# A change to a kernel

A Trainium2 kernel in raw Bass. Each change is traced through the code before it is run; then its result is given, and at the end why.

## The inputs

From the reference program:

~~~python
kernel_name = 'mk_seq_preln_d1_jaxref_r4_7b5705'
_drawn_inputs = setup_inputs
def setup_inputs(seed: int=0):
    np.random.seed(seed)
    _w = jnp.asarray
    def _L0_attn_setup():
        import jax, jax.numpy as jnp
        import numpy as np
        D_MODEL = 512
        N_HEADS = 32
        N_KV_HEADS = 8
        D_K = D_MODEL // N_HEADS
        REPS = N_HEADS // N_KV_HEADS
        B, S = (2, 512)
        key = jax.random.key(seed)
        ks = jax.random.split(key, 6)
        sd = 1.0 / np.sqrt(D_MODEL)
        return {'x': jax.random.normal(ks[0], (B, S, D_MODEL), jnp.float32), 'Wq': jax.random.normal(ks[1], (D_MODEL, N_HEADS * D_K), jnp.float32) * sd, 'bq': jnp.zeros((N_HEADS * D_K,), jnp.float32), 'Wk': jax.random.normal(ks[2], (D_MODEL, N_KV_HEADS * D_K), jnp.float32) * sd, 'bk': jnp.zeros((N_KV_HEADS * D_K,), jnp.float32), 'Wv': jax.random.normal(ks[3], (D_MODEL, N_KV_HEADS * D_K), jnp.float32) * sd, 'bv': jnp.zeros((N_KV_HEADS * D_K,), jnp.float32), 'Wo': jax.random.normal(ks[4], (N_HEADS * D_K, D_MODEL), jnp.float32) * sd, 'bo': jnp.zeros((D_MODEL,), jnp.float32)}
    _L0_attn_in = _L0_attn_setup()
    def _L0_ffn_setup():
        import jax, jax.numpy as jnp
        import numpy as np
        NUM_EXPERTS_PER_TOK = 2
        key = jax.random.key(seed)
        k1, k2, k3, k4 = jax.random.split(key, 4)
        B, S, D, O, E = (4, 512, 512, 512, 8)
        x = jax.random.normal(k1, (B, S, D), dtype=jnp.float32)
        gate_w = jax.random.normal(k2, (E, D), dtype=jnp.float32) * (1.0 / np.sqrt(D))
        expert_w = jax.random.normal(k3, (E, O, D), dtype=jnp.float32) * (1.0 / np.sqrt(D))
        expert_b = jax.random.normal(k4, (E, O), dtype=jnp.float32) * 0.01
        return {'x': x, 'gate_w': gate_w, 'expert_w': expert_w, 'expert_b': expert_b}
    _L0_ffn_in = _L0_ffn_setup()
    _d = {'L0_attn_x': _L0_attn_in['x'], 'L0_attn_Wq': _L0_attn_in['Wq'], 'L0_attn_bq': _L0_attn_in['bq'], 'L0_attn_Wk': _L0_attn_in['Wk'], 'L0_attn_bk': _L0_attn_in['bk'], 'L0_attn_Wv': _L0_attn_in['Wv'], 'L0_attn_bv': _L0_attn_in['bv'], 'L0_attn_Wo': _L0_attn_in['Wo'], 'L0_attn_bo': _L0_attn_in['bo'], 'L0_ffn_gate_w': _L0_ffn_in['gate_w'], 'L0_ffn_expert_w': _L0_ffn_in['expert_w'], 'L0_ffn_expert_b': _L0_ffn_in['expert_b']}
    _x0 = _d['L0_attn_x']
    _d['L0_attn_x'] = jax.random.normal(jax.random.fold_in(jax.random.key(seed), 1), (1, 2048, 512), dtype=_x0.dtype)
    del _x0
    return _d
def setup_inputs(seed=0):
    import zlib
    import numpy as np
    out = dict(_drawn_inputs(seed))
    spreads = {'L0_attn_bq': (0.0, 0.312),
     'L0_attn_bk': (0.0, 0.8),
     'L0_attn_bv': (0.0, 0.1),
     'L0_attn_bo': (0.0, 0.1)}
    factors = {'L0_ffn_expert_b': 8.0}
    for name, (base, spread) in spreads.items():
        noise = np.random.default_rng([zlib.crc32(name.encode()), seed]).standard_normal(out[name].shape)
        drawn = base * np.exp(spread * noise) if base else spread * noise
        out[name] = jnp.asarray(drawn.astype(out[name].dtype))
    for name, factor in factors.items():
        out[name] = (out[name] * factor).astype(out[name].dtype)
    return out
~~~

## The kernel

This version passes the check below. Parts that the changes do not touch are left out, as marked.

~~~python
from contextlib import ExitStack
import concourse.bass as bass
from concourse import mybir
ALU = mybir.AluOpType
ACT = mybir.ActivationFunctionType
AX = mybir.AxisListType
F32 = mybir.dt.float32
BF16 = mybir.dt.bfloat16
U32 = mybir.dt.uint32
F32R = mybir.dt.float32r
P = 128
EPS = 1e-5
def preln_attention_moe(nc, x, Wq, bq, Wk, bk, Wv, bv, Wo, bo, gate_w, expert_w, expert_b, out):
    _, T, D = x.shape
    E = gate_w.shape[1]
    KVD = Wk.shape[1]
    DK = 16
    G = KVD // DK
    REP = D // KVD
    KD = D // P
    CH = 512
    NC = T // CH
    TT = CH // P
    NKT = T // P
    NKC = T // CH
    N = G * NC
    SCALE = DK ** -0.5
    Q_PART = [0, 1, 2, 0, 1, 0]
    K_PART = [0, 0, 0, 1, 1, 2]
    NTERM = len(Q_PART)
    CROW = NTERM * DK
    SROW = CROW + 3
    PROJ = [(0, 0)] + [(0, u) for u in range(1, 5)] + [(c, 0) for c in range(1, NC)]
    EARLY = len(PROJ)
    PROJ += [(c, u) for c in range(1, NC) for u in range(1, 5)]
    PROJ_BANK = [u if p < EARLY else [0, 1, 6, 7][u - 1] for p, (c, u) in enumerate(PROJ)]
    SLOTS = 8
    SPLIT, MAX_T = 9, 10
    PRING = 16
    UNITS = NKT * REP
    SBANKS = [0, 1, 7]
    RING = [("score", u) for u in range(UNITS)]
    RING.insert(REP * 2 + 3, ("outputs", 0))
    RING.insert(REP * MAX_T + 4, ("maxima", 0))
    assert len(RING) % len(SBANKS) == 0
    MUNITS = REP * TT * NKC // 2
    AHEAD = MUNITS - 2 * SPLIT
    def maximum_of(i, kt):
        return (i + 1, AHEAD + 2 * kt) if kt < SPLIT else (i + 2, 2 * (kt - SPLIT))
    NS = 2 * T // P + E - 1
    SR = 4
    slots_x = nc.dram_tensor("slots_x", [NS * P, D], F32).ap()
    slots_y = nc.dram_tensor("slots_y", [NS * P, D], F32).ap()
    q_parts = nc.dram_tensor("q_parts", [3, D, T], BF16).ap()
    k_parts = nc.dram_tensor("k_parts", [3, KVD, T], BF16).ap()
    heads_out = nc.dram_tensor("heads_out", [NC, P, TT, G + 1, REP * DK], F32).ap()
    x_t = x.rearrange("a (n p) d -> p (a n) d", p=P)
    out_t = out.rearrange("a (n p) d -> p (a n) d", p=P)
    with ExitStack() as ctx:
        def sb(name, shape, dt=F32):
            return ctx.enter_context(nc.sbuf_tensor(name, shape, dt))
        def sem(name):
            return ctx.enter_context(nc.semaphore(name))
        bank = ctx.enter_context(nc.psum_tensor("bank", [P, 8, CH], F32))
        v_cur = sb("v_cur", [P, NKT, 2 * DK])
        wg_sb = sb("wg_sb", [P, KD, E])
        be_sb = sb("be_sb", [P, D])
        ident = sb("ident", [P, P])
        bq_sb = sb("bq_sb", [P, KD])
        bk_sb = sb("bk_sb", [P, 1])
        bo_sb = sb("bo_sb", [P, D])
        ones = sb("ones", [P, P])
        before = sb("before", [P, P])
        before_tile = sb("before_tile", [P, NKT + 1, E])
        upto = sb("upto", [P, E, E])
        rev = sb("rev", [P, NKT, E])
        steps128 = sb("steps128", [P, E, NKT])
        slot_no = sb("slot_no", [1, NS, E])
# ... lines 79 to 86 left out
        table_warm = sb("table_warm", [P, 2])
        max_kc = sb("max_kc", [P, MUNITS])
        max_q = sb("max_q", [P, REP * TT])
        negmax = sb("negmax", [REP * TT, P])
        shift = sb("shift", [REP * TT, 3, P], BF16)
        o_acc = sb("o_acc", [P, CH])
        o_rec = sb("o_rec", [P, TT, REP, 1])
        o_norm = sb("o_norm", [P, TT, REP, DK])
        gates = sb("gates", [P, NKT, E])
        g_w = sb("g_w", [P, 2, NKT, 1])
        slot_i = sb("slot_i", [P, 2, NKT], U32)
        expert_i = sb("expert_i", [1, NS], U32)
        g_pad = sb("g_pad", [P, 2, P])
        g_padT = sb("g_padT", [P, 2, P])
        def in_turn(*turns):
            made = []
            for turn in turns:
                with ExitStack() as stack:
                    made.append([stack.enter_context(nc.sbuf_tensor(name, shape, dt)) for name, shape, dt in turn])
            return made
        with nc.sbuf_tensor("xT", [P, NC, KD, CH], F32) as xT:
            pass
        with nc.sbuf_tensor("we_raw", [P, E, KD, D], F32) as we_raw:
            pass
        we_lo = sb("we_lo", [P, E, KD, D], F32R)
        ((wo_raw, wo_hi), (wo_lo,), (xn2, logits, logits2, pick, first, second, chosen, top, g_exp, totals, counts,
                                     tiles_of, grid, grid8, slot_f, expert_cmp, expert_f)) = in_turn(
            [("wo_raw", [P, KD, D], F32), ("wo_hi", [P, KD, D], F32R)],
            [("wo_lo", [P, KD, D], F32R)],
            [("xn2", [P, SR, D], F32),
# ... lines 117 to 122 left out
             ("top", [P, 4, NKT, 1], F32),
             ("g_exp", [P, 3, NKT, 1], F32),
             ("totals", [P, P], F32),
             ("counts", [P, E], F32),
# ... lines 127 to 133 left out
        ys = sb("ys", [P, SR, D])
        (arena_q, arena_k, arena_p, v_all), = in_turn(
            [("arena_q", [P, 8192], F32),
             ("arena_k", [P, 8192], F32),
             ("arena_p", [P, 8192], F32),
             ("v_all", [P, NKT, KVD], F32)])
        x2_all = sb("x2_all", [P, NKT, D])
        EA = 4
        (_, xg, xgT, lgT, _, atT_hi, atT_lo, at), (we_hi, x2T_hi, x2T_lo) = in_turn(
            [("we_hi_early", [P, EA, KD, D], F32R),
             ("xg", [P, 2, D], F32), ("xgT", [P, 2, KD, P], F32),
             ("lgT", [E, CH], F32),
             ("spare", [P, 3 * D], F32),
             ("atT_hi", [P, 2, KD, P], F32R), ("atT_lo", [P, 2, KD, P], F32R),
# ... lines 148 to 177 left out
        proj_full = sem("proj_full")
        proj_evac = sem("proj_evac")
        v_full = sem("v_full")
        v_evac = sem("v_evac")
        hi_ready = sem("hi_ready")
        split_step = sem("split_step")
        parts_ready = sem("parts_ready")
        parts_stored = sem("parts_stored")
        step_n = sem("step_n")
# ... lines 187 to 191 left out
        pv_done = sem("pv_done")
        v_ready = sem("v_ready")
        m_full = sem("m_full")
        m_done = sem("m_done")
        maxq_ready = sem("maxq_ready")
        mT_full = sem("mT_full")
# ... lines 198 to 233 left out
        gd_ready = sem("gd_ready")
        ge_ready = sem("ge_ready")
        chosen_ready = sem("chosen_ready")
        tot_full = sem("tot_full")
# ... lines 238 to 250 left out
        y_evac = sem("y_evac")
        ys_dma = [sem(f"ys_dma{b}") for b in range(SR)]
        yt_dma = [sem(f"yt_dma{b}") for b in range(SR)]
        sum1 = sem("sum1")
        sum2 = sem("sum2")
        out_dma = sem("out_dma")
        sp_passed = sem("sp_passed")
        dve_passed = sem("dve_passed")
        def ring_bank(entry):
            return SBANKS[RING.index(entry) % len(SBANKS)]
        B_OUT, B_MAX = ring_bank(("outputs", 0)), ring_bank(("maxima", 0))
        block = ctx.enter_context(nc.Block())
        @block.gpsimd
        def _(pool):
            pool.memset(ident[:, :], 0.0).then_inc(pool_step, 1)
            pool.wait_ge(pool_step, 1)
            pool.affine_select(out=ident[:, :], in_=ident[:, :], compare_op=ALU.not_equal, fill=1.0,
                               base=0, pattern=[[-1, P]], channel_multiplier=1).then_inc(ident_ready, 1)
            pool.memset(ones[:, :], 1.0).then_inc(pool_step, 1)
            pool.memset(before[:, :], 1.0).then_inc(pool_step, 1)
            pool.memset(upto[:, :, :], 1.0).then_inc(pool_step, 1)
            pool.wait_ge(pool_step, 4)
            pool.affine_select(out=before[:, :], in_=before[:, :], compare_op=ALU.is_gt, fill=0.0,
                               base=0, pattern=[[1, P]], channel_multiplier=-1).then_inc(pool_step, 1)
            pool.affine_select(out=upto[:, :, :], in_=upto[:, :, :], compare_op=ALU.is_ge, fill=0.0,
                               base=0, pattern=[[1, E], [-1, E]], channel_multiplier=0).then_inc(pool_step, 1)
            pool.iota(rev[:, :, :], [[0, NKT], [-1, E]], base=E, channel_multiplier=0,
                      allow_small_or_imprecise_dtypes=True).then_inc(pool_step, 1)
            pool.iota(steps128[:, :, :], [[0, E], [P, NKT]], base=0, channel_multiplier=0,
                      allow_small_or_imprecise_dtypes=True).then_inc(pool_step, 1)
            pool.iota(slot_no[:, :, :], [[1, NS], [0, E]], base=0, channel_multiplier=0,
                      allow_small_or_imprecise_dtypes=True).then_inc(pool_step, 1)
            pool.wait_ge(eye_ready, 1)
            pool.affine_select(out=before_tile[:, :, :], in_=before_tile[:, :, :], compare_op=ALU.is_gt, fill=0.0,
                               base=0, pattern=[[E, NKT + 1], [0, E]], channel_multiplier=-1).then_inc(pool_step, 1)
            pool.dma_start(wo_raw[:, :, :], Wo.rearrange("(k p) n -> p k n", p=P)).then_inc(wo_dma, 16)
            pool.wait_ge(pool_step, 10)
            pool.wait_ge(ident_ready, 1)
            pool.memset(k_st[CROW:SROW, 0, :], 1.0).then_inc(ones_ready, 1)
            pool.wait_ge(ones_ready, 1)
            for p, (c, u) in enumerate(PROJ):
                pool.wait_ge(hi_ready, p + 1)
                pool.tensor_tensor(qf[:, u, :], qf[:, u, :], parts[:, u, 0, :], ALU.subtract).then_inc(split_step, 1)
                pool.wait_ge(split_step, 2 * p + 1)
                pool.tensor_copy(parts[:, u, 1, :], qf[:, u, :]).then_inc(split_step, 1)
                pool.wait_ge(split_step, 2 * p + 2)
                pool.tensor_tensor(parts[:, u, 2, :], qf[:, u, :], parts[:, u, 1, :], ALU.subtract).then_inc(parts_ready, 1)
            def place_values(g):
                pool.tensor_copy(v_cur[:, :, 0:DK], v_all[:, :, bass.ds(g * DK, DK)]).then_inc(v_ready, 1)
            pool.wait_ge(parts_ready, len(PROJ))
            pool.wait_ge(v_evac, NC)
            place_values(0)
            pool.wait_ge(parts_stored, 16 * len(PROJ))
            pool.wait_ge(v_ready, 1)
            pool.memset(k_st[CROW:SROW, 1:G, :], 1.0).then_inc(ones_ready, 1)
            pool.wait_ge(consts, 4)
            for z in range(NS):
                pool.dma_start(slots_x[z * P:(z + 1) * P, :], be_sb[:, :]).then_inc(zero_dma, 16)
            pool.wait_ge(zero_dma, 16 * NS)
            pool.dma_start(be_sb[0:E, :], expert_b).then_inc(wc_dma, 16)
            pool.dma_start(bo_sb[:, :], bo.partition_broadcast(P)).then_inc(wc_dma, 16)
            pool.dma_start(wg_sb[:, :, :], gate_w.rearrange("(k p) n -> p k n", p=P)).then_inc(wc_dma, 16)
            pool.wait_ge(proj_full, len(PROJ))
            for e in range(E):
                pool.dma_start(we_raw[:, e, :, :],
                               expert_w[e].rearrange("(k p) n -> p k n", p=P)).then_inc(wc_dma, 16)
            pool.wait_ge(ones_ready, 2)
            with pool.Fori(1, G) as g:
                pool.wait_ge(pv_done, PRING // REP + NKT * NC * g)
                place_values(g)
            pool.wait_ge(wc_dma, 16 * (3 + E))
            pool.wait_ge(s_full, UNITS * N)
            for c in range(NC):
                pool.dma_start(x2_all[:, c * TT:(c + 1) * TT, :], x_t[:, c * TT:(c + 1) * TT, :]).then_inc(xr_dma, 16)
                pool.wait_ge(xr_dma, 16 * (c + 1))
                for t in range(TT):
                    tile = x2_all[:, c * TT + t, :]
                    pool.tensor_tensor(tile, tile, bo_sb[:, :], ALU.add).then_inc(xb_ready, 1)
            pool.wait_ge(slots_ready, 1)
            for n in range(NKT):
                pool.wait_ge(xn2_ready, n + 1)
                for a in range(2):
                    pool.indirect_dma_start(slots_x, bass.IndirectOffsetOnAxis(ap=slot_i[:, a, n:n + 1], axis=0),
                                            xn2[:, n % SR, :], None).then_inc(sc_dma[n % SR], 16)
            for b in range(SR):
                pool.wait_ge(ys_dma[b], 16 * (len(range(b, NS, SR)) + 1))
            pool.wait_ge(xt_evac, 2 + NS)
            for n in range(NKT):
                pool.wait_ge(sum2, n + 1)
                for a, buf in enumerate((xs, ys)):
                    pool.indirect_dma_start(buf[:, n % SR, :], None, slots_y,
                                            bass.IndirectOffsetOnAxis(ap=slot_i[:, a, n:n + 1],
                                                                      axis=0)).then_inc(yt_dma[n % SR], 16)
        @block.sync
        def _(sp):
# ... lines 346 to 356 left out
            def wait_first(s, value):
                sp.wait_ge(s, value)
                sp.sem_inc(sp_passed, 1)
            def store_parts(p):
                c, u = PROJ[p]
                sp.wait_ge(parts_ready, p + 1)
                dst = k_parts if u == 0 else q_parts[:, (u - 1) * P:u * P, :]
                sp.dma_start(dst[:, :, c * CH:(c + 1) * CH].rearrange("a p s -> p a s"),
                             parts[:, u, :, :]).then_inc(parts_stored, 16)
            def load_keys(groups, done):
                for t in range(NTERM):
                    src = k_parts[K_PART[t]].rearrange("(g d) s -> d g s", d=DK)
                    sp.dma_start(k_st[t * DK:(t + 1) * DK, groups, :], src[:, groups, :]).then_inc(done, 16)
            def load_queries(j):
                g, qc, slot = j // NC, j % NC, j % SLOTS
                for t in range(NTERM):
                    src = q_parts[Q_PART[t]].rearrange("(f d) s -> d f s", d=DK)
                    sp.dma_start(q_st[t * DK:(t + 1) * DK, bass.ds(slot, 1), :, :].squeeze(1),
                                 src[:, bass.ds(g * REP, REP), bass.ds(qc * CH, CH)]).then_inc(q_dma, 16)
                wait_first(q_dma, 16 * NTERM * (j + 1))
            def place_shift(j):
                wait_first(shift_ready, j + 1)
                for a in range(3):
                    dst = q_st[CROW + a:CROW + a + 1, bass.ds(j % SLOTS, 1), :, :].squeeze(1)
                    sp.dma_start(dst.rearrange("o h (t q) -> o (h t) q", t=TT),
                                 shift[:, a, :]).then_inc(shift_dma, 16)
                wait_first(shift_dma, 1 + 48 * (j + 1))
            def store_heads(i):
                wait_first(onorm_ready, 1 + i + 1)
                slot = i + NC - 1
                dst = heads_out[bass.ds(slot % NC, 1)].squeeze(0)
                sp.dma_start(dst[:, :, bass.ds(slot // NC, 1), :].squeeze(2),
                             o_norm[:, :, :, :].rearrange("p t h d -> p t (h d)")).then_inc(o_dma, 16)
            for p in range(EARLY):
                store_parts(p)
            sp.wait_ge(parts_stored, 16 * EARLY)
            load_keys(slice(0, 1), k0_dma)
            load_queries(0)
            for c in range(1, NC):
                for p in range(EARLY + 4 * (c - 1), EARLY + 4 * c):
                    store_parts(p)
                if c == NC - 2:
                    place_shift(0)
                sp.wait_ge(parts_stored, 16 * (EARLY + 4 * c))
                load_queries(c)
            load_keys(slice(1, G), kr_dma)
# ... lines 403 to 412 left out
            def load_heads(c):
                src = heads_out[bass.ds(c, 1)].squeeze(0)
                sp.dma_start(at[:, bass.ds((c + 1) % 2, 1), :, :].squeeze(1),
                             src[:, :, 1:G + 1, :].rearrange("p t g f -> p t (g f)")).then_inc(at_dma, 16)
            sp.wait_ge(o_dma, 1 + 16 * (N - 2))
            sp.wait_ge(v_ready, G)
            load_heads(0)
            store_heads(N - 2)
# ... lines 421 to 432 left out
            def load_slots(s, b):
                sp.dma_start(xs[:, b, :], slots_x[bass.ds(s * P, P), :]).then_inc(xs_dma[b], 16)
            def store_slots(s, b):
                wait_first(y_evac, SR + s + 1)
                sp.dma_start(slots_y[bass.ds(s * P, P), :], ys[:, b, :]).then_inc(ys_dma[b], 16)
# ... lines 438 to 456 left out
        def _(act):
# ... lines 458 to 468 left out
            def deviation(c):
                act.wait_ge(mv_ready, c + 1)
                act.activation(std[:, :], mv[:, :, 1], ACT.Sqrt, bias=eps_sb[:, 0:1]).then_inc(std_ready, 1)
            def evacuate_transposes(c):
                for t in range(TT):
                    act.wait_ge(t_full, c * TT + t + 1)
                    act.activation(xT[:, c, :, t * P:(t + 1) * P],
                                   bank[:, 6 + t % 2, :].rearrange("p (k s) -> p k s", k=KD),
                                   ACT.Copy).then_inc(t_evac, 1)
            def evacuate_projection(p):
                u = PROJ[p][1]
                act.wait_ge(proj_full, p + 1)
                bias = bk_sb[:, 0:1] if u == 0 else bq_sb[:, u - 1:u]
                act.activation(qf[:, u, :], bank[:, PROJ_BANK[p], :], ACT.Identity, bias=bias).then_inc(proj_evac, 1)
                act.wait_ge(proj_evac, p + 1)
                act.activation(parts[:, u, 0, :], qf[:, u, :], ACT.Copy).then_inc(hi_ready, 1)
            act.activation(table_warm[:, 0:1], eps_sb[:, :], ACT.Sqrt)
# ... lines 486 to 491 left out
            for c in range(1, NC):
# ... lines 493 to 496 left out
                evacuate_projection(4 + c)
            for p in range(EARLY, len(PROJ)):
                if PROJ[p][1] == 1:
                    act.wait_ge(parts_stored, 16 * p)
                evacuate_projection(p)
                if p == EARLY + 3:
                    act.wait_ge(wo_dma, 16)
                    act.activation(wo_hi[:, :, :], wo_raw[:, :, :], ACT.Copy).then_inc(wo_split, 1)
                    act.activation(table_warm[:, 1:2], eps_sb[:, :], ACT.Exp)
            def copy_outputs(i):
                act.wait_ge(pv_done, PRING // REP + NKT * i)
                act.activation(o_acc[:, :], bank[:, 6, :], ACT.Copy).then_inc(o_ready, 1)
# ... lines 509 to 518 left out
            def hi(dst, src):
                return act.activation(dst, src, ACT.Copy)
            def expert_hi(e):
                hi(we_hi[:, bass.ds(e, 1), :, :].squeeze(1), we_raw[:, bass.ds(e, 1), :, :].squeeze(1)).then_inc(we_split, 1)
            def attention_hi(n, t):
                act.wait_ge(at_full, n + 1)
                hi(atT_hi[:, t % 2, :, :], bank[:, 2 + t % 2, :].rearrange("p (k s) -> p k s", k=KD)).then_inc(at_hi, 1)
            def gate_evac(g, t):
                act.wait_ge(gt_full, g + 1)
                act.activation(xgT[:, t % 2, :, :], bank[:, t % 2, :].rearrange("p (k s) -> p k s", k=KD),
                               ACT.Copy).then_inc(gt_evac, 1)
            def logits_evac(k):
                act.wait_ge(lg_full, k + 1)
                act.activation(lgT[:, :], bank[0:E, 6, :], ACT.Copy).then_inc(lgT_ready, 1)
# ... lines 533 to 559 left out
            def transposed_hi(q, b):
                act.wait_ge(xt_full, q + 1)
                hi(x2T_hi[:, b, :, :], bank[:, 5 + b, :].rearrange("p (k s) -> p k s", k=KD)).then_inc(xt_hi, 1)
            def output_evac(s, b):
                act.wait_ge(y_full, s + 1)
                act.wait_ge(ys_dma[b], 16 * (s // SR + 1) if isinstance(s, int) else 16 * (s // SR) + 16)
                act.activation(ys[:, b, :], bank[:, b, :], ACT.Copy).then_inc(y_evac, 1)
            act.wait_ge(gd_ready, 1)
            act.activation(g_exp[:, 1, :, :], g_exp[:, 0, :, :], ACT.Exp).then_inc(ge_ready, 1)
            for e in range(EA, E):
                expert_hi(e)
# ... lines 571 to 574 left out
            def slot_step(s, b):
                if not (isinstance(s, int) and s == NS - 1):
                    transposed_hi(s + 1, (b + 1) % 2)
                output_evac(s, b)
# ... lines 579 to 585 left out
        def _(pe):
            pe.wait_ge(ident_ready, 1)
            pe.wait_ge(consts, 4)
            def transpose_chunk(c):
                for t in range(TT):
                    pe.wait_ge(xn_ready, c * TT + t + 1)
                    pe.wait_ge(t_evac, c * TT + t + 1)
                    for k in range(KD):
                        mm = pe.transpose(bank[:, 6 + t % 2, k * P:(k + 1) * P], xn[:, t, k * P:(k + 1) * P], ident[:, :])
                    mm.then_inc(t_full, 1)
            def projection_step(p, k):
                c, u = PROJ[p]
                before_p = [q for q in range(p) if PROJ_BANK[q] == PROJ_BANK[p]]
                if k == 0 and before_p:
                    pe.wait_ge(proj_evac, before_p[-1] + 1)
                w = wk_sb[:, k, :] if u == 0 else wq_sb[:, k, (u - 1) * P:u * P]
                mm = pe.matmul(bank[:, PROJ_BANK[p], :], w, xT[:, c, k, :], start=(k == 0), stop=(k == KD - 1))
                if k == KD - 1:
                    mm.then_inc(proj_full, 1)
            for c in range(NC):
# ... lines 606 to 611 left out
                if c > 0:
                    pe.wait_ge(v_evac, c)
                for t in range(TT):
                    for k in range(KD):
# ... lines 616 to 622 left out
            def max_unit(j, m):
                h, qt, half = m // (2 * TT), m // 2 % TT, m % 2
                pe.wait_ge(m_done, MUNITS * j + m + 1)
                qo = (j % SLOTS) * (REP * CH) + h * CH + qt * P
                for q in range(2):
                    mm = pe.matmul(bank[:, 2 + 2 * (m % 2) + q, :], q_flat[0:CROW, bass.ds(qo, P)],
                                   k_flat[0:CROW, bass.ds((j // NC) * T + (2 * half + q) * CH, CH)],
                                   start=True, stop=True)
                mm.then_inc(m_full, 1)
            def max_transpose(j):
                pe.wait_ge(maxq_ready, j + 1)
                pe.transpose(bank[0:REP * TT, B_MAX, 0:P], max_q[:, :], ident[:, :]).then_inc(mT_full, 1)
            def ring_bank_free(i, entry):
                r = RING.index(entry) - len(SBANKS)
                kind, u = RING[r]
                if r < 0:
                    pe.wait_ge(p_ready, UNITS * i + u - UNITS + len(SBANKS) + 1)
                elif kind == "score":
                    pe.wait_ge(p_ready, len(SBANKS) + UNITS * i + u + 1)
                elif kind == "outputs":
                    pe.wait_ge(onorm_ready, 2 + i)
                else:
                    pe.wait_ge(neg_ready, min(i, N - 2) + 3 if isinstance(i, int) else i + 3)
            def score_unit(i, u):
                kt, h = u // REP, u % REP
                ring_bank_free(i, ("score", u))
                qo = (i % SLOTS) * (REP * CH) + h * CH
                pe.matmul(bank[:, ring_bank(("score", u)), :], k_flat[0:SROW, bass.ds((i // NC) * T + kt * P, P)],
                          q_flat[0:SROW, bass.ds(qo, CH)], start=True, stop=True).then_inc(s_full, 1)
            def value_product(i, kt):
                pe.wait_ge(p_ready, len(SBANKS) + UNITS * i + REP * (kt + 1))
                for h in range(REP):
                    mm = pe.matmul(bank[32 * h:32 * h + 32, 6, :], v_cur[:, kt, :],
                                   probs[:, (REP * kt + h) % PRING, :],
                                   start=(kt == 0), stop=(kt == NKT - 1))
                mm.then_inc(pv_done, 1)
            def output_transpose(i):
                pe.wait_ge(o_ready, i + 1)
                if isinstance(i, int) and i == N:
                    pe.wait_ge(p_ready, len(SBANKS) + UNITS * N)
                else:
                    ring_bank_free(i, ("outputs", 0))
                for t in range(TT):
                    mm = pe.transpose(bank[:, B_OUT, t * P:(t + 1) * P], o_acc[:, t * P:(t + 1) * P], ident[:, :])
                mm.then_inc(oT_full, 1)
            steps = [(p, k) for p in range(EARLY, len(PROJ)) for k in range(KD)]
            ALONE = 14
            for p, k in steps[:ALONE]:
                projection_step(p, k)
            pe.wait_ge(proj_evac, EARLY)
            pe.wait_ge(v_evac, NC)
            pe.wait_ge(k0_dma, 16 * NTERM)
            pe.wait_ge(q_dma, 16 * NTERM)
            for n in range(MUNITS + AHEAD):
                j, m = divmod(n, MUNITS)
                if n == MUNITS:
                    pe.wait_ge(q_dma, 16 * NTERM * 2)
                max_unit(j, m)
                if n == MUNITS + 1:
                    pe.wait_ge(proj_evac, len(PROJ) - 4)
                    max_transpose(0)
                rest, units = len(steps) - ALONE, MUNITS + AHEAD
                if (n + 1) * rest // units > n * rest // units:
                    p, k = steps[ALONE + n * rest // units]
                    if n > MUNITS and k == 0 and PROJ_BANK[p] == B_MAX:
                        pe.wait_ge(neg_ready, 1 + 1)
                    projection_step(p, k)
            pe.wait_ge(proj_evac, len(PROJ))
            def attention_step(i, kt):
                j, m = maximum_of(i, kt)
                with_max = not isinstance(i, int) or j < N
                if kt == SPLIT and with_max:
                    pe.wait_ge(q_dma, 16 * NTERM * (j + 1))
                    pe.wait_ge(kr_dma, 16 * NTERM)
                    pe.wait_ge(ones_ready, 2)
                score_unit(i, REP * kt)
                score_unit(i, REP * kt + 1)
                if with_max:
                    max_unit(j, m)
                score_unit(i, REP * kt + 2)
                if kt >= 1:
                    if kt == 1:
                        pe.wait_ge(v_ready, i // NC + 1)
                        pe.wait_ge(o_ready, i + 1)
                    value_product(i, kt - 1)
                elif not (isinstance(i, int) and i == 0):
                    value_product(i - 1, NKT - 1)
                if kt == 2:
                    output_transpose(i)
                if kt == MAX_T and not (isinstance(i, int) and i == N - 1):
                    ring_bank_free(i, ("maxima", 0))
                    max_transpose(i + 1)
                if with_max:
                    max_unit(j, m + 1)
                score_unit(i, REP * kt + 3)
            def first_step(i):
                pe.wait_ge(shift_dma, 1 + 48 * (i + 1))
                attention_step(i, 0)
            def other_steps(i):
                for kt in range(1, NKT):
                    attention_step(i, kt)
            first_step(0)
# ... lines 725 to 732 left out
            def product(out_, lhs, rhs, first=True, last=True):
                terms = [(lhs[0], rhs[0]), (lhs[1], rhs[0]), (lhs[0], rhs[1])]
                for q, (a, w) in enumerate(terms):
                    for k in range(KD):
                        mm = pe.matmul(out_, a(k), w(k), start=(q == 0 and k == 0), stop=(q == 2 and k == KD - 1))
                return mm
            pe.wait_ge(m_done, 2 + MUNITS * N)
            pe.wait_ge(o_ready, N + 1)
            pe.wait_ge(p_ready, len(SBANKS) + UNITS * N)
            pe.wait_ge(wlo_ready, 1)
            def transpose_attention(n, t, half):
                pe.wait_ge(at_evac, n + 1)
                for k in range(KD):
                    mm = pe.transpose(bank[:, 2 + t % 2, k * P:(k + 1) * P], at[:, half, t, k * P:(k + 1) * P], ident[:, :])
                mm.then_inc(at_full, 1)
            def gate_transpose(g):
                pe.wait_ge(xg_ready, g + 1)
                pe.wait_ge(gt_evac, g + 1)
                for k in range(KD):
                    mm = pe.transpose(bank[:, g % 2, k * P:(k + 1) * P], xg[:, g % 2, k * P:(k + 1) * P], ident[:, :])
                mm.then_inc(gt_full, 1)
            def gate_logits(g):
                k, t = g // TT, g % TT
                if t == 0 and k > 0:
                    pe.wait_ge(lgT_ready, k)
                pe.wait_ge(gt_evac, 2 + g + 1)
                for d in range(KD):
                    mm = pe.matmul(bank[0:E, 6, t * P:(t + 1) * P], wg_sb[:, d, :], xgT[:, g % 2, d, :],
                                   start=(d == 0), stop=(d == KD - 1))
                if t == TT - 1:
                    mm.then_inc(lg_full, 1)
            def logits_back(k):
                pe.wait_ge(lgT_ready, k + 1)
                for t in range(TT):
                    n = k * TT + t
                    mm = pe.transpose(bank[:, 7, n * E:(n + 1) * E], lgT[:, t * P:(t + 1) * P], ident[0:E, 0:E])
                return mm
# ... lines 770 to 797 left out
            def transpose_x(q, b, src):
                pe.wait_ge(xt_evac, q + 1)
                for k in range(KD):
                    mm = pe.transpose(bank[:, 5 + b, k * P:(k + 1) * P], src[:, k * P:(k + 1) * P], ident[:, :])
                mm.then_inc(xt_full, 1)
            def halves(b):
                return [lambda k: x2T_hi[:, b, k, :], lambda k: x2T_lo[:, b, k, :]]
# ... lines 805 to 820 left out
            def transpose_slots(s, b):
                pe.wait_ge(xs_dma[b], 16 * (s // SR + 1) if isinstance(s, int) else 16 * (s // SR) + 16)
                transpose_x(s, b % 2, xs[:, b, :])
            def slot_step(s, b):
                expert = pe.value_load(expert_i[0:1, bass.ds(s, 1)], min_val=0, max_val=E - 1)
                if not (isinstance(s, int) and s == NS - 1):
                    transpose_slots(s + 1, (b + 1) % SR)
                pe.wait_ge(xt_evac, 2 + s + 1)
                pe.wait_ge(y_evac, s + 1)
                product(bank[:, b, :], halves(b % 2),
                        [lambda k: we_hi[:, bass.ds(expert, 1), k, :].squeeze(1),
                         lambda k: we_lo[:, bass.ds(expert, 1), k, :].squeeze(1)]).then_inc(y_full, 1)
# ... lines 833 to 842 left out
        def _(dve):
# ... lines 844 to 848 left out
            dve.memset(eps_sb[:, :], EPS).then_inc(consts, 1)
            dve.memset(v_cur[:, :, DK:2 * DK], 1.0).then_inc(consts, 1)
            dve.memset(g_pad[:, :, :], 0.0).then_inc(consts, 1)
            dve.memset(be_sb[:, :], 0.0).then_inc(consts, 1)
# ... lines 853 to 856 left out
            def chain(s, base):
                n = [0]
                def link(ins):
                    n[0] += 1
                    ins.then_inc(s, 1)
                    dve.wait_ge(s, base + n[0])
                    dve.sem_inc(dve_passed, 1)
                return link
            STEPS_N = TT * 2 + 1
            def normalise_chunk(c):
# ... lines 867 to 873 left out
                dve.wait_ge(std_ready, c + 1)
                link(dve.reciprocal(rstd[:, :], std[:, :]))
                if c > 0:
                    dve.wait_ge(t_full, TT * c)
                for t in range(TT):
                    dve.tensor_scalar(xn[:, t, :], x_all[:, bass.ds(c * TT + t, 1), :].squeeze(1), mv[:, t, 0:1],
                                      rstd[:, t:t + 1], ALU.subtract, ALU.mult).then_inc(xn_ready, 1)
            def evacuate_values(c):
                dve.wait_ge(v_full, c + 1)
                dve.tensor_tensor(v_all[:, c * TT:(c + 1) * TT, :], bank[:, 5, :].rearrange("p (t n) -> p t n", t=TT),
                                  bv_sb[:, :, :], ALU.add).then_inc(v_evac, 1)
            normalise_chunk(0)
            for c in range(1, NC):
# ... lines 887 to 889 left out
            def reduce_unit(j, m):
                dve.wait_ge(m_full, MUNITS * j + m + 1)
                dve.reduce_max(max_kc[:, m:m + 1], bank[:, 2 + 2 * (m % 2):4 + 2 * (m % 2), :].rearrange("p a s -> p (a s)"),
                               AX.X).then_inc(m_done, 1)
            def combine_max(j):
                dve.wait_ge(m_done, 2 + MUNITS * (j + 1))
                dve.reduce_max(max_q[:, :], max_kc[:, :].rearrange("p (r c) -> p r c", c=2),
                               AX.X).then_inc(maxq_ready, 1)
            def make_shift(j, part):
                base = 3 * j
                if part == 0:
                    dve.wait_ge(mT_full, j + 1)
                    dve.wait_ge(shift_dma, 1 + 48 * j)
                    dve.tensor_scalar(negmax[:, :], bank[0:REP * TT, B_MAX, 0:P], -1.0, None,
                                      ALU.mult).then_inc(neg_ready, 1)
                elif part == 1:
                    dve.wait_ge(neg_ready, 1 + j + 1)
# ... lines 907 to 917 left out
            def normalise(i):
                dve.wait_ge(oT_full, i + 1)
                dve.wait_ge(o_dma, 1 + 16 * i)
                o = bank[:, B_OUT, :].rearrange("p (t h f) -> p t h f", t=TT, h=REP)
                dve.reciprocal(o_rec[:, :, :, :], o[:, :, :, DK:DK + 1]).then_inc(rec_ready, 1)
                dve.wait_ge(rec_ready, i + 1)
                dve.tensor_tensor(o_norm[:, :, :, :], o[:, :, :, 0:DK], o_rec[:, :, :, :].to_broadcast([P, TT, REP, DK]),
                                  ALU.mult).then_inc(onorm_ready, 1)
            for m in range(MUNITS):
                reduce_unit(0, m)
            combine_max(0)
            dve.wait_ge(maxq_ready, 1)
            for m in range(AHEAD):
                reduce_unit(1, m)
                if 2 <= m < 7:
                    make_shift(0, m - 2)
            def round_(i):
                last = isinstance(i, int) and i == N - 1
                for kt in range(NKT):
                    for half in range(2):
# ... lines 938 to 940 left out
                        if kt == 2 and half == 0:
                            normalise(i)
                        part = 2 * (kt - MAX_T) + half
                        if 0 <= part < 5 and not last:
                            make_shift(i + 1, part)
                    if kt == SPLIT and last:
                        dve.wait_ge(wo_split, 1)
                        dve.tensor_tensor(wo_lo[:, :, :], wo_raw[:, :, :], wo_hi[:, :, :],
                                          ALU.subtract).then_inc(wlo_ready, 1)
                    if kt == SPLIT - 1 and not last:
                        combine_max(i + 1)
                        dve.wait_ge(maxq_ready, i + 2)
# ... lines 953 to 957 left out
            def expert_lo(e):
                dve.wait_ge(we_split, e + 1)
                dve.tensor_tensor(we_lo[:, bass.ds(e, 1), :, :].squeeze(1), we_raw[:, bass.ds(e, 1), :, :].squeeze(1),
                                  we_hi[:, bass.ds(e, 1), :, :].squeeze(1), ALU.subtract).then_inc(elo_ready, 1)
            def attention_lo(n, t):
                dve.wait_ge(at_hi, n + 1)
                dve.tensor_tensor(atT_lo[:, t % 2, :, :], bank[:, 2 + t % 2, :].rearrange("p (k s) -> p k s", k=KD),
                                  atT_hi[:, t % 2, :, :], ALU.subtract).then_inc(at_evac, 1)
            STEPS_C = TT * 2 + 2
            def gate_tile(g, t):
                dve.wait_ge(gt_evac, g + 1)
                dve.sem_inc(dve_passed, 1)
                dve.tensor_scalar(xg[:, t % 2, :], x2_all[:, bass.ds(g, 1), :].squeeze(1),
                                  mv2[:, bass.ds(g, 1), 0], rstd2[:, bass.ds(g, 1)],
                                  ALU.subtract, ALU.mult).then_inc(xg_ready, 1)
            def deviations(c):
                dve.wait_ge(std2_ready, c)
                dve.reciprocal(rstd2[:, bass.ds(TT * (c - 1), TT)], std2[:, bass.ds(TT * (c - 1), TT)]).then_inc(step_c, 1)
                dve.wait_ge(step_c, STEPS_C * c)
                dve.sem_inc(dve_passed, 1)
            def attention_chunk(c, with_gate, last):
                base = STEPS_C * c
                def passed(step):
                    dve.wait_ge(step_c, base + step)
                    dve.sem_inc(dve_passed, 1)
                for t in range(TT):
# ... lines 984 to 991 left out
                    dve.wait_ge(xb_ready, TT * c + t + 1)
                    dve.tensor_tensor(tile, bank[:, 4 + t % 2, :], tile, ALU.add).then_inc(x2_ready, 1)
                    if t > 0:
                        passed(2 * t - 1)
# ... lines 996 to 1002 left out
                dve.bn_aggr(mv[:, TT - 1, :], stats[:, TT - 1, :]).then_inc(step_c, 1)
                passed(2 * TT)
                dve.tensor_copy(mv2[:, bass.ds(c * TT, TT), :], mv[:, :, :]).then_inc(step_c, 1)
                passed(2 * TT + 1)
                dve.sem_inc(mv2_ready, 1)
            attention_lo(0, 0)
            attention_chunk(0, False, False)
            with dve.Fori(1, NC - 1) as c:
                attention_chunk(c, True, False)
            attention_chunk(NC - 1, True, True)
            deviations(NC)
            for t in range(TT):
                gate_tile(TT * (NC - 1) + t, t)
            def normalise_tile(n, b):
                dve.tensor_scalar(xn2[:, b, :], x2_all[:, bass.ds(n, 1), :].squeeze(1),
                                  mv2[:, bass.ds(n, 1), 0], rstd2[:, bass.ds(n, 1)],
                                  ALU.subtract, ALU.mult).then_inc(xn2_ready, 1)
            def transposed_lo(q, b):
                dve.wait_ge(xt_hi, q + 1)
                dve.tensor_tensor(x2T_lo[:, b, :, :], bank[:, 5 + b, :].rearrange("p (k s) -> p k s", k=KD),
                                  x2T_hi[:, b, :, :], ALU.subtract).then_inc(xt_evac, 1)
            link = chain(step_g, 0)
            tok = [P, NKT, E]
            dve.wait_ge(gl_full, 1)
            link(dve.memset(chosen[:, NKT:NKT + 1, :], 0.0))
            link(dve.tensor_copy(logits[:, :, :], bank[:, 7, 0:NKT * E].rearrange("p (n e) -> p n e", e=E)))
            def choose(src, a, mask):
                link(dve.reduce_max(top[:, 2 * a, :, :].squeeze(2), src[:, :, :], AX.X))
                link(dve.tensor_tensor(pick[:, :, :], src[:, :, :], top[:, 2 * a, :, :].to_broadcast(tok), ALU.is_equal))
                link(dve.tensor_tensor(pick[:, :, :], pick[:, :, :], rev[:, :, :], ALU.mult))
                link(dve.reduce_max(top[:, 2 * a + 1, :, :].squeeze(2), pick[:, :, :], AX.X))
                link(dve.tensor_tensor(mask[:, :, :], rev[:, :, :], top[:, 2 * a + 1, :, :].to_broadcast(tok),
                                       ALU.is_equal))
            choose(logits, 0, first)
            link(dve.scalar_tensor_tensor(logits2[:, :, :], first[:, :, :], -3e38, logits[:, :, :], ALU.mult, ALU.add))
            choose(logits2, 1, second)
            dve.tensor_tensor(chosen[:, 0:NKT, :], first[:, :, :], second[:, :, :], ALU.add).then_inc(chosen_ready, 1)
            dve.tensor_tensor(g_exp[:, 0, :, :], top[:, 2, :, :], top[:, 0, :, :], ALU.subtract).then_inc(gd_ready, 1)
            dve.wait_ge(tot_full, 1)
            dve.tensor_copy(totals[:, :], bank[:, 4, 256:256 + P]).then_inc(tot_ready, 1)
            dve.wait_ge(ge_ready, 1)
            link(dve.tensor_scalar(g_exp[:, 2, :, :], g_exp[:, 1, :, :], 1.0, None, ALU.add))
            link(dve.reciprocal(g_w[:, 0, :, :], g_exp[:, 2, :, :]))
            link(dve.tensor_tensor(g_w[:, 1, :, :], g_exp[:, 1, :, :], g_w[:, 0, :, :], ALU.mult))
            dve.wait_ge(rank_full, 1)
            link(dve.tensor_copy(counts[:, :], bank[:, 4, P:P + E]))
            link(dve.tensor_tensor(grid[:, :, :], counts[:, :].unsqueeze(2).to_broadcast([P, E, NKT]), steps128[:, :, :],
                                   ALU.is_gt))
            link(dve.reduce_sum(tiles_of[:, 0, :], grid[:, :, :], AX.X))
            link(dve.tensor_tensor(grid8[:, :, :], tiles_of[:, 0:1, :].to_broadcast([P, E, E]), upto[:, :, :], ALU.mult))
            link(dve.reduce_sum(tiles_of[:, 1, :], grid8[:, :, :], AX.X))
            link(dve.tensor_tensor(tiles_of[:, 2, :], tiles_of[:, 1, :], tiles_of[:, 0, :], ALU.subtract))
            link(dve.tensor_scalar(tiles_of[:, 2, :], tiles_of[:, 2, :], float(P), None, ALU.mult))
            link(dve.tensor_tensor(pick[:, :, :], bank[:, 4, 0:P].rearrange("p (n e) -> p n e", e=E),
                                   tiles_of[:, 2:3, :].to_broadcast(tok), ALU.add))
            link(dve.tensor_tensor(logits[:, :, :], pick[:, :, :], first[:, :, :], ALU.mult))
            link(dve.tensor_tensor(logits2[:, :, :], pick[:, :, :], second[:, :, :], ALU.mult))
            link(dve.reduce_sum(slot_f[:, 0, :], logits[:, :, :], AX.X))
            link(dve.reduce_sum(slot_f[:, 1, :], logits2[:, :, :], AX.X))
            dve.tensor_copy(slot_i[:, :, :], slot_f[:, :, :]).then_inc(slots_ready, 1)
            link(dve.tensor_tensor(expert_cmp[:, :, :], tiles_of[0:1, 1:2, :].to_broadcast([1, NS, E]),
                                   slot_no[:, :, :], ALU.is_le))
            link(dve.reduce_sum(expert_f[:, :], expert_cmp[:, :, :], AX.X))
            link(dve.tensor_scalar(expert_f[:, :], expert_f[:, :], float(E - 1), None, ALU.min))
            dve.tensor_copy(expert_i[:, :], expert_f[:, :]).then_inc(expert_ready, 1)
            link(dve.tensor_tensor(first[:, :, :], first[:, :, :], g_w[:, 0, :, :].to_broadcast(tok), ALU.mult))
            link(dve.tensor_tensor(second[:, :, :], second[:, :, :], g_w[:, 1, :, :].to_broadcast(tok), ALU.mult))
            link(dve.tensor_tensor(gates[:, :, :], first[:, :, :], second[:, :, :], ALU.add))
            def gate_columns(n, b):
                dve.tensor_copy(g_pad[:, b, 0:E], gates[:, bass.ds(n, 1), :].squeeze(1)).then_inc(gw_ready, 1)
            def add_bias(n, b):
                tile = x2_all[:, bass.ds(n, 1), :].squeeze(1)
                dve.wait_ge(bias_full, n + 1)
                dve.tensor_tensor(tile, bank[:, b, :], tile, ALU.add).then_inc(bias_done, 1)
            gate_columns(0, 0)
            gate_columns(1, 1)
            for n in range(2):
                normalise_tile(n, n)
            for n in range(NKT):
                if n + 2 < NKT:
                    if n + 2 >= SR:
                        dve.wait_ge(sc_dma[(n + 2) % SR], 32 * ((n + 2) // SR))
                        dve.sem_inc(dve_passed, 1)
                    normalise_tile(n + 2, (n + 2) % SR)
                add_bias(n, n % 2)
                if n + 2 < NKT:
                    gate_columns(n + 2, n % 2)
                if n % 4 == 3:
                    expert_lo(EA + n // 4)
            with dve.Fori(0, (NS - 1) // 2) as m:
                for b in range(2):
                    transposed_lo(2 * m + b, b)
            transposed_lo(NS - 1, 0)
            for n in range(NKT):
                dve.wait_ge(yt_dma[n % SR], 32 * (n // SR + 1))
                dve.wait_ge(bias_done, 2 + n + 1)
                dve.scalar_tensor_tensor(x2_all[:, n, :], xs[:, n % SR, :], g_w[:, 0, n, :], x2_all[:, n, :],
                                         ALU.mult, ALU.add).then_inc(sum1, 1)
                dve.wait_ge(sum1, n + 1)
                dve.scalar_tensor_tensor(x2_all[:, n, :], ys[:, n % SR, :], g_w[:, 1, n, :], x2_all[:, n, :],
                                         ALU.mult, ALU.add).then_inc(sum2, 1)
_INS = ["L0_attn_x", "L0_attn_Wq", "L0_attn_bq", "L0_attn_Wk", "L0_attn_bk", "L0_attn_Wv", "L0_attn_bv",
        "L0_attn_Wo", "L0_attn_bo", "L0_ffn_gate_w", "L0_ffn_expert_w", "L0_ffn_expert_b"]
def kernel(**inputs):
    import numpy as np
    import concourse.bacc as bacc
# ... lines 1109 to 1111 left out
    for name in _INS:
# ... lines 1113 to 1121 left out
        args.append(nc.dram_tensor(f"in_{name}", a.shape, mybir.dt.from_np(a.dtype), kind="ExternalInput").ap())
    out = nc.dram_tensor("out_y", arrays["in_L0_attn_x"].shape, F32, kind="ExternalOutput").ap()
# ... lines 1124 to 1127 left out
~~~

## The check

Each version is built for the chip and then run in the instruction-level simulator with its race detector on. The run must end, and the outputs must be finite and agree with the reference within bounds. A version can fail by a data race, a semaphore race, a deadlock, NaN or inf, wrong values, a read of memory that it has not written, or a refusal by the build. The simulator fills memory that was never written with NaN and refuses most reads of bytes that still belong to an earlier tile.

## Change 1, to the kernel above

~~~diff
--- before.py
+++ after.py
@@ -35,7 +35,7 @@
     PROJ += [(c, u) for c in range(1, NC) for u in range(1, 5)]
     PROJ_BANK = [u if p < EARLY else [0, 1, 6, 7][u - 1] for p, (c, u) in enumerate(PROJ)]
     SLOTS = 8
-    SPLIT, MAX_T = 9, 10
+    SPLIT, MAX_T = 10, 11
     PRING = 16
     UNITS = NKT * REP
     SBANKS = [0, 1, 7]
@@ -288,20 +288,21 @@
             pool.wait_ge(ident_ready, 1)
             pool.memset(k_st[CROW:SROW, 0, :], 1.0).then_inc(ones_ready, 1)
             pool.wait_ge(ones_ready, 1)
+            def place_values(g):
+                pool.tensor_copy(v_cur[:, :, 0:DK], v_all[:, :, bass.ds(g * DK, DK)]).then_inc(v_ready, 1)
             for p, (c, u) in enumerate(PROJ):
+                if p == EARLY + 4:
+                    pool.wait_ge(parts_ready, p)
+                    pool.wait_ge(v_evac, NC)
+                    place_values(0)
+                    pool.wait_ge(v_ready, 1)
                 pool.wait_ge(hi_ready, p + 1)
                 pool.tensor_tensor(qf[:, u, :], qf[:, u, :], parts[:, u, 0, :], ALU.subtract).then_inc(split_step, 1)
                 pool.wait_ge(split_step, 2 * p + 1)
                 pool.tensor_copy(parts[:, u, 1, :], qf[:, u, :]).then_inc(split_step, 1)
                 pool.wait_ge(split_step, 2 * p + 2)
                 pool.tensor_tensor(parts[:, u, 2, :], qf[:, u, :], parts[:, u, 1, :], ALU.subtract).then_inc(parts_ready, 1)
-            def place_values(g):
-                pool.tensor_copy(v_cur[:, :, 0:DK], v_all[:, :, bass.ds(g * DK, DK)]).then_inc(v_ready, 1)
-            pool.wait_ge(parts_ready, len(PROJ))
-            pool.wait_ge(v_evac, NC)
-            place_values(0)
             pool.wait_ge(parts_stored, 16 * len(PROJ))
-            pool.wait_ge(v_ready, 1)
             pool.memset(k_st[CROW:SROW, 1:G, :], 1.0).then_inc(ones_ready, 1)
             pool.wait_ge(consts, 4)
             for z in range(NS):
@@ -673,15 +674,16 @@
             pe.wait_ge(v_evac, NC)
             pe.wait_ge(k0_dma, 16 * NTERM)
             pe.wait_ge(q_dma, 16 * NTERM)
-            for n in range(MUNITS + AHEAD):
+            rest, units = len(steps) - ALONE, MUNITS + AHEAD
+            for n in range(units):
                 j, m = divmod(n, MUNITS)
                 if n == MUNITS:
                     pe.wait_ge(q_dma, 16 * NTERM * 2)
                 max_unit(j, m)
                 if n == MUNITS + 1:
-                    pe.wait_ge(proj_evac, len(PROJ) - 4)
+                    done = [q for q, _ in steps[:ALONE + n * rest // units] if PROJ_BANK[q] == B_MAX]
+                    pe.wait_ge(proj_evac, done[-1] + 1)
                     max_transpose(0)
-                rest, units = len(steps) - ALONE, MUNITS + AHEAD
                 if (n + 1) * rest // units > n * rest // units:
                     p, k = steps[ALONE + n * rest // units]
                     if n > MUNITS and k == 0 and PROJ_BANK[p] == B_MAX:
@@ -1040,10 +1042,6 @@
             dve.tensor_tensor(g_exp[:, 0, :, :], top[:, 2, :, :], top[:, 0, :, :], ALU.subtract).then_inc(gd_ready, 1)
             dve.wait_ge(tot_full, 1)
             dve.tensor_copy(totals[:, :], bank[:, 4, 256:256 + P]).then_inc(tot_ready, 1)
-            dve.wait_ge(ge_ready, 1)
-            link(dve.tensor_scalar(g_exp[:, 2, :, :], g_exp[:, 1, :, :], 1.0, None, ALU.add))
-            link(dve.reciprocal(g_w[:, 0, :, :], g_exp[:, 2, :, :]))
-            link(dve.tensor_tensor(g_w[:, 1, :, :], g_exp[:, 1, :, :], g_w[:, 0, :, :], ALU.mult))
             dve.wait_ge(rank_full, 1)
             link(dve.tensor_copy(counts[:, :], bank[:, 4, P:P + E]))
             link(dve.tensor_tensor(grid[:, :, :], counts[:, :].unsqueeze(2).to_broadcast([P, E, NKT]), steps128[:, :, :],
@@ -1065,6 +1063,10 @@
             link(dve.reduce_sum(expert_f[:, :], expert_cmp[:, :, :], AX.X))
             link(dve.tensor_scalar(expert_f[:, :], expert_f[:, :], float(E - 1), None, ALU.min))
             dve.tensor_copy(expert_i[:, :], expert_f[:, :]).then_inc(expert_ready, 1)
+            dve.wait_ge(ge_ready, 1)
+            link(dve.tensor_scalar(g_exp[:, 2, :, :], g_exp[:, 1, :, :], 1.0, None, ALU.add))
+            link(dve.reciprocal(g_w[:, 0, :, :], g_exp[:, 2, :, :]))
+            link(dve.tensor_tensor(g_w[:, 1, :, :], g_exp[:, 1, :, :], g_w[:, 0, :, :], ALU.mult))
             link(dve.tensor_tensor(first[:, :, :], first[:, :, :], g_w[:, 0, :, :].to_broadcast(tok), ALU.mult))
             link(dve.tensor_tensor(second[:, :, :], second[:, :, :], g_w[:, 1, :, :].to_broadcast(tok), ALU.mult))
             link(dve.tensor_tensor(gates[:, :, :], first[:, :, :], second[:, :, :], ALU.add))
~~~

### Trace

1. The hunks, in order.
   - Hunk 1: `SPLIT, MAX_T` go from 9, 10 to 10, 11. This touches AHEAD, `maximum_of`, the RING index of the maxima entry, B_MAX, the DVE parts of `make_shift`, and the kt of `combine_max` and wo_lo.
   - Hunk 2: Pool's `place_values(0)` moves into the projection loop at p == EARLY + 4. It touches v_cur, v_all, v_evac, v_ready and parts_ready, and `wait_ge(parts_ready, len(PROJ))` goes.
   - Hunk 3: PE's wait before `max_transpose(0)` becomes `done[-1] + 1`. It touches proj_evac and bank B_MAX.
   - Hunks 4 and 5: the ge_ready wait and three links on g_exp and g_w move below the expert_i copy.

2. Constants. T=2048, G=8, NC=4, REP=4, NKT=16, N=32, MUNITS=32, UNITS=64. AHEAD goes from 14 to 12. `maximum_of(i, kt)` gives (i+1, 12..31) for kt 0..9 and (i+2, 0..11) for kt 10..15. The prologue covers units 0..11 of j=1, so each unit of each j occurs once. AHEAD is even, so the bank pair by m%2 still alternates.

3. Ring. `RING.insert(REP * MAX_T + 4, ...)` now inserts at 48; outputs stay at 11. Length is 66, divisible by 3. Score 46 has index 47, maxima 48, score 47 index 49. PE at kt=11 issues scores 44, 45, a max unit, score 46, a value product, `max_transpose`, a max unit, score 47, which matches ring order. B_OUT = SBANKS[2] = 7. B_MAX was SBANKS[44%3] = 7 and is now SBANKS[0] = 0. The bank has moved, so every guard on it needs testing.

4. Steady guard on bank 0. For maxima, r=45 is score 44, and the wait is p_ready >= 3+64i+45, so its reader has finished. The next user is index 51, score 49 (kt=12): r=48 is the maxima entry, and the wait is neg_ready >= i+3. `make_shift(i+1, 0)` raises neg_ready to 1+(i+2), equal. DVE does it at kt=11, half 0, after mT_full, which PE raises before max unit m+1 of kt=11. DVE does not need a later PE instruction to get there, so no cycle.

5. Does the last round, which skips the transpose, leave score 49 unguarded against the reader of score 44? Its wait is neg_ready >= min(31,30)+3 = 33, which says nothing of ACT. Score 48 (index 50) comes before it on PE and waits for r=47, score 46, p_ready >= 3+64·31+47. That is later than score 44's count, so score 44 has been read. Closed.

6. Maxima data. Units 30 and 31 of i+1 are reduced at kt=9 = SPLIT-1. `combine_max(i+1)` waits m_done >= 2+32(i+2), then maxq_ready, before unit 0 of i+2 overwrites max_kc[0] at kt=10. The transpose at kt=11 waits maxq_ready i+2. The five shift parts fall on kt 11, 11, 12, 12, 13, below 16. PE waits `shift_dma` at `first_step(i+1)`, so a later shift costs only time.

7. Prologue on PE. steps has 12·4=48 entries, p=8..19; ALONE=14, rest=34, units=44. At n=33: 33·34//44 = 25, so 39 steps have been issued, through p=17, k=2. Bank 0 belongs to u=1: p=8, 12, 16. `done[-1]` = 16, wait proj_evac >= 17. p=16 is steps 32..35, already issued, so its evacuation is possible and the right one for bank 0. The old value len(PROJ)-4 = 16 would not have covered it.

8. Can the wait for 17 deadlock? ACT for p=16 (u=1) waits `parts_stored` >= 256, stores 0..15. SP at c=2 issues stores 12..15 before `place_shift(0)`, which is what depends on the transpose. Those stores need parts_ready 16, from Pool. SP reaches them after load_queries(1), needing parts_stored 192. None of this needs PE past p=15. p=16's store sits behind place_shift(0), but ACT does not need it until no later u=1 projection exists. No cycle.

9. After the transpose, does a projection overwrite bank 0? Remaining steps are p=17 k=3 (bank 1), p=18 (bank 6), p=19 (bank 7). None is in bank 0, so the neg_ready branch never fires. p=18 and p=19 wait proj_evac 15 and 16. The next bank 0 write is score 0, behind `pe.wait_ge(shift_dma, 1 + 48)`. `place_shift(0)` waits shift_ready, and the shift is computed from negmax, whose writer raises neg_ready; part 1 waits for it. DVE's read of bank 0 is over. DVE runs `make_shift(0, ·)` at m=2..6, inside AHEAD=12, and its m=2 needs `max_unit(1,2)` at n=34, which PE reaches with no wait on the shift.

10. Queries. At n=32 PE waits q_dma for two loads; p=8..11 (16 steps) are long issued. At i=0, kt=10 it waits for three loads, kr_dma and ones_ready 2 before j=2 is read; SP reaches those after place_shift(0), without any attention round. With SPLIT later, these waits only move later, still before the first unit of i+2.

11. Pool hunk. At p=12 Pool waits parts_ready 12 (its own twelve increments, p=0..11), then v_evac 4. DVE's `evacuate_values(3)` needs PE's chunk 3, issued before the ALONE steps. PE in chunks needs evacuation of early projections only, and parts of p<12 need no more. No cycle. v_all is complete at v_evac 4. v_cur columns 0:16 have no earlier reader: value_product waits v_ready 1. The memset of columns 16:32 is disjoint. v_ready still totals 8, and `place_values(g)` still waits pv_done 4+64g.

12. What did v_ready 1 used to imply? That all parts were ready. PE passes it at kt=1, while scores and probs begin at kt=0 without it, so the printed readers need only v_cur. The later `wait_ge(parts_stored, 320)` implies parts_ready 20, so the removed wait loses nothing there. we_raw's load over xT still waits proj_full 20. The layout of parts and qf is left out and is not guessed at.

13. Gate hunk. ACT raises ge_ready after gd_ready alone, with no need of slots or expert_i, so the later wait cannot block. Between old and new place DVE writes counts, grid, tiles_of, pick, logits, logits2, slot_f and expert buffers, all allocated side by side with g_exp in one turn; g_w has its own buffer. Nothing in between reads g_w. The first reader is `first * g_w[:, 0]`, after three linked instructions. `link` numbers itself, so step_g stays consistent. The Trainium skill's "VectorE: DVE Perf Modes" warns that same-engine read-after-write needs a semaphore; each link waits, so it is met. expert_ready and slots_ready now come sooner, and their consumers wait for their own data: xn2_ready, gw_ready.

14. Left out in part: `round_` (lines 938-940), make_shift parts, SP's loop and PE's peeled rounds. If they use maximum_of and RING as the printed ones do, they follow the constants; no printed line shows a hard-coded bank or kt.

15. Forecast. The riskiest new access is the transpose of round 0's maxima into bank 0, after projection 16 used it; `pe.wait_ge(proj_evac, done[-1] + 1)` closes it at 17, and score 0 is held by shift_dma. No fault was found in the printed lines; the forecast is a pass.

Verdict before the run: it passes the check (chance of passing: 88 in 100).

### Result

The version passed the check.

## Why change 1 passed

A near version failed with a data race:

~~~text
PsumBankConflict: PSUM bank conflict (core 0): PE WRITE(bank) and the earlier Activation READ(bank) both use PSUM bank 0, partitions 0-31, and nothing orders them: the earlier instruction is Activation instruction #65 and engine PE is only synchronized with Activation instructions through #63.
Prior Instruction I-1276 : ACT Activation wait:S[proj_full]>=17 out=[dt.float32@arena_k_set+2304:[[8192, 128], [1, 512]]] in=[dt.float32@bank_set:[[4096, 128], [1, 512]], dt.float32@bq_sb_set:[[4, 128], [1, 1]], 1, 0] func=ActivationFunctionType.Identity  update:S[proj_evac]++1
[cut]
~~~

From that version to this one:

~~~diff
--- before.py
+++ after.py
@@ -675,5 +675,6 @@
             pe.wait_ge(k0_dma, 16 * NTERM)
             pe.wait_ge(q_dma, 16 * NTERM)
-            for n in range(MUNITS + AHEAD):
+            rest, units = len(steps) - ALONE, MUNITS + AHEAD
+            for n in range(units):
                 j, m = divmod(n, MUNITS)
                 if n == MUNITS:
@@ -681,7 +682,7 @@
                 max_unit(j, m)
                 if n == MUNITS + 1:
-                    pe.wait_ge(proj_evac, len(PROJ) - 4)
+                    done = [q for q, _ in steps[:ALONE + n * rest // units] if PROJ_BANK[q] == B_MAX]
+                    pe.wait_ge(proj_evac, done[-1] + 1)
                     max_transpose(0)
-                rest, units = len(steps) - ALONE, MUNITS + AHEAD
                 if (n + 1) * rest // units > n * rest // units:
                     p, k = steps[ALONE + n * rest // units]
~~~

The easiest place to break was `max_transpose(0)`. With `MAX_T` 11 the maxima entry sits at ring index 48, so `B_MAX` becomes bank 0, where it was bank 7. By n = 33, 14 + 33·34//44 = 39 projection steps are issued. They include all of projection 16, which uses bank 0. ACT must have read that bank before PE transposes into it. `pe.wait_ge(proj_evac, done[-1] + 1)` waits for 17, and `evacuate_projection(16)` raises exactly that count.

The near version waited for `len(PROJ) - 4` = 16, which only covers projection 15. Its message names an ACT read of bank 0 with `wait:S[proj_full]>=17`, which is projection 16's evacuation. It is Activation #65, while PE was synchronized only through #63, which fits projection 15's evacuation with one ACT copy between them. The PE writer is cut from the message and is likely `max_transpose(0)`, whose 16 output rows fit the partitions 0-31 named.

In the passing kernel the constant 16 was right: `B_MAX` was bank 7, and its last issued projection was 15.

The rule comes from the message: PE's write and ACT's read of one bank and quadrant must be ordered. The Trainium skill's "PSUM — Partial Sum Buffer" also says that such accesses at the same time raise a collision error.

On a chip. No chip run of this version is shown, and a pass in the simulator leaves that open.

The trace in hindsight. The forecast was right. Step 7 decided it: `done[-1]` = 16, a wait for 17, and the old 16 too low. Steps 3 and 9 supply the moved bank and the later guard.

Step 13, "all allocated side by side with g_exp in one turn", is false for `expert_i`, which has its own `sb("expert_i", ...)`. DVE also writes `slot_i` in that span, likewise a buffer of its own. Neither harms `g_exp`. The same step calls `first * g_w[:, 0]` the first reader of `g_w`, but the third moved instruction, which writes `g_w[:, 1]`, already reads `g_w[:, 0]`; the `link` wait before it covers that read.

Step 11, "parts of p<12 need no more", is false. `steps[:ALONE]` ends at p=11, k=1, so projection 11 finishes only after the `k0_dma` and `q_dma` waits and the first max units. None of these waits for `v_ready`, so there is still no cycle.

Step 14, "no printed line shows a hard-coded bank or kt", is false: `bank[:, 6, :]` and `if kt == 2` are printed. Neither depends on `SPLIT` or `MAX_T`.

Steps 11, 12 and 14 leaned partly on left-out lines. The pass settles for the simulator that the moved `place_values(0)`, the later `ge_ready` wait and the unseen parts of `round_` cause no race or deadlock.

To carry over. When a schedule constant moves a ring entry to another PSUM bank, recompute which earlier producer last used the new bank at that point of the prologue, and check that the semaphore value waited for covers its reader.
